# Rescheduling the per-graph side matmuls, start sums and one-hot work across the chunks of each step in the five-engine GNN kernel

A Trainium2 kernel in raw Bass, reviewed for correctness before it was run.

## The reference

~~~python
import numpy as np
import jax
import jax.numpy as jnp
def _softmax(x, axis=-1):
    return jax.nn.softmax(x, axis=axis)
def _gelu(x):
    return jax.nn.gelu(x, approximate=True)
def _silu(x):
    return jax.nn.silu(x)
def _sigmoid(x):
    return jax.nn.sigmoid(x)
def _layernorm(x, axis=-1, eps=1e-5):
    m = jnp.mean(x, axis=axis, keepdims=True)
    v = jnp.var(x, axis=axis, keepdims=True)
    return (x - m) / jnp.sqrt(v + eps)
def _scatter_add(tgt, idx, src, axis=0):
    return tgt.at[idx].add(src)
def _segment_sum(src, seg, n):
    return jax.ops.segment_sum(src, seg, n)
kernel_name = 'mk_adj_preln_d2_adj_64_eb52b3'
def setup_inputs(seed: int = 0):
    np.random.seed(seed)
    _w = jnp.asarray
    def _rec_inputs():
        import jax
        import jax.numpy as jnp
        _gk = jax.random.key(seed)
        x = -0.006082 + 1.001 * jax.random.normal(jax.random.fold_in(_gk, 1), (128, 128, 64), jnp.float32)
        _a = jax.random.bernoulli(jax.random.fold_in(_gk, 2), 0.0625, (128, 128, 128))
        _a = jnp.logical_or(_a, jnp.swapaxes(_a, -1, -2))
        _a = jnp.logical_or(_a, jnp.eye(128, dtype=bool))
        _af = _a.astype(jnp.float32)
        _af = _af * jax.random.uniform(jax.random.fold_in(_gk, 3), (128, 128, 128), jnp.float32, 0.05, 4.42607)
        adj = _af
        return x, adj
    x, adj = _rec_inputs()
    def _L0_gnn_setup():
        import jax, jax.numpy as jnp
        import numpy as np
        key = jax.random.key(seed)
        ks = jax.random.split(key, 6)
        B, N, F, H, O = (2, 512, 64, 192, 64)
        x = jax.random.normal(ks[0], (B, N, F), dtype=jnp.float32)
        adj = jax.random.normal(ks[1], (B, N, N), dtype=jnp.float32)
        W1 = jax.random.normal(ks[2], (2 * F, H), dtype=jnp.float32) * (1.0 / np.sqrt(2 * F))
        b1 = jax.random.normal(ks[3], (H,), dtype=jnp.float32) * 0.02
        W2 = jax.random.normal(ks[4], (H, O), dtype=jnp.float32) * (1.0 / np.sqrt(H))
        b2 = jax.random.normal(ks[5], (O,), dtype=jnp.float32) * 0.02
        return {'x': x, 'adj': adj, 'W1': W1, 'b1': b1, 'W2': W2, 'b2': b2}
    _L0_gnn_all = _L0_gnn_setup()
    _L0_gnn_in = {k: v for k, v in _L0_gnn_all.items() if k in ('W1', 'b1', 'W2', 'b2', )}
    del _L0_gnn_all
    def _L1_gnn_setup():
        import jax, jax.numpy as jnp
        import numpy as np
        B, N, F_IN, F_OUT = (32, 2048, 64, 64)
        key = jax.random.key(seed)
        k1, k2, k3 = jax.random.split(key, 3)
        vertices = jax.random.normal(k1, (B, N, F_IN), dtype=jnp.float32)
        g_mat = jax.random.uniform(k2, (B, N, N), dtype=jnp.float32)
        W = jax.random.normal(k3, (F_OUT, F_IN), dtype=jnp.float32) * (1.0 / np.sqrt(F_IN))
        return {'vertices': vertices, 'g_mat': g_mat, 'W': W}
    _L1_gnn_all = _L1_gnn_setup()
    _L1_gnn_in = {k: v for k, v in _L1_gnn_all.items() if k in ('W', )}
    del _L1_gnn_all
    return {
        "x": x,
        "adj": adj,
        "L0_gnn_W1": _L0_gnn_in["W1"],
        "L0_gnn_b1": _L0_gnn_in["b1"],
        "L0_gnn_W2": _L0_gnn_in["W2"],
        "L0_gnn_b2": _L0_gnn_in["b2"],
        "L1_gnn_W": _L1_gnn_in["W"],
    }
def reference(x, adj, L0_gnn_W1, L0_gnn_b1, L0_gnn_W2, L0_gnn_b2, L1_gnn_W):
    import jax
    import jax.numpy as jnp
    def _L0_gnn_ref(x, adj, W1, b1, W2, b2):
        import jax, jax.numpy as jnp
        import numpy as np
        F = x.shape[-1]
        mask = (adj > 0.0).astype(x.dtype)
        W1a, W1b = (W1[:F], W1[F:])
        xj_proj = x @ W1a
        diff = x[:, :, None, :] - x[:, None, :, :]
        h = jax.nn.relu(xj_proj[:, :, None, :] + diff @ W1b + b1)
        hm = jnp.einsum('bjkh,bjk->bjh', h, mask)
        deg = jnp.sum(mask, axis=-1)
        return hm @ W2 + deg[..., None] * b2
    def _L1_gnn_ref(vertices, g_mat, W):
        import jax, jax.numpy as jnp
        import numpy as np
        B, N, F_IN, F_OUT = (32, 2048, 64, 64)
        agg = jnp.einsum('bnm,bmf->bnf', g_mat, vertices)
        out = jnp.einsum('bnf,of->bno', agg, W)
        return out
    h = jnp.maximum(_layernorm(x, axis=-1), 0.0)
    x = x + _L0_gnn_ref(h, adj, L0_gnn_W1, L0_gnn_b1, L0_gnn_W2, L0_gnn_b2)
    h = jnp.maximum(_layernorm(x, axis=-1), 0.0)
    x = x + _L1_gnn_ref(h, adj, L1_gnn_W)
    return x
_drawn_inputs = setup_inputs
def setup_inputs(seed=0):
    import zlib
    import numpy as np
    out = dict(_drawn_inputs(seed))
    spreads = {}
    factors = {}
    for name, (base, spread) in spreads.items():
        noise = np.random.default_rng([zlib.crc32(name.encode()), seed]).standard_normal(out[name].shape)
        drawn = base * np.exp(spread * noise) if base else spread * noise
        out[name] = jnp.asarray(drawn.astype(out[name].dtype))
    for name, factor in factors.items():
        out[name] = (out[name] * factor).astype(out[name].dtype)
    return out
~~~

## The kernel before

This version passed the check below.

Parts that the change does not touch are left out, as marked.

~~~python
from contextlib import ExitStack
import concourse.bass as bass
from concourse import mybir
F32 = mybir.dt.float32
F16 = mybir.dt.float16
I32 = mybir.dt.int32
ALU = mybir.AluOpType
ACT = mybir.ActivationFunctionType
AX_X = mybir.AxisListType.X
EPS = 1e-5
SLOTS = 4
BANKS = 2
PER_BANK = SLOTS // BANKS
RING = 3
REGULAR = 4
CHUNKS = REGULAR + 1
COVERED = REGULAR * SLOTS
PARTS = 8
GROUP = 2
QUAD = 4
HOT_RING = 6
BODY = 6
STORE = 4
def gnn_kernel(nc, x, adjT, W1a, W1b, b1, W2, b2, W3T, CONSTS, out):
    N, B, F = x.shape
    H = W1a.shape[1]
    O = W2.shape[1]
    H2 = H - N
    ROW = PER_BANK * H
    PER_PART = B // PARTS
    QUADS = PER_PART // QUAD
    GROUPS = PARTS // GROUP
    LOOPED = (N - COVERED) // SLOTS
    SHIFT = SLOTS.bit_length() - 1
    assert N == 128 and B == N and F == O and N < H <= 256 and ROW <= 512 and 2 * H + 2 * O <= 512 and 4 * N <= 512
    assert BODY % 2 == 0 and CHUNKS * BODY % RING == 0 and REGULAR * BODY // 2 % HOT_RING == 0 and HOT_RING == REGULAR + 2 and 1 << SHIFT == SLOTS and QUADS + 2 <= RING * BANKS
    with ExitStack() as ctx:
        def sb(name, shape, dt=F32):
            return ctx.enter_context(nc.sbuf_tensor(name, shape, dt))
        def sem(name):
            return ctx.enter_context(nc.semaphore(name))
# ... lines 42 to 74 left out
        P = sb("P", [N, 2, H])
        PQ = sb("PQ", [N, 2, 2, 2 * H], F16)
# ... lines 77 to 108 left out
        ring = ctx.enter_context(nc.psum_tensor("ring", [N, RING, BANKS, 512], F32))
        prep = ctx.enter_context(nc.psum_tensor("prep", [N, 512], F32))
        post = ctx.enter_context(nc.psum_tensor("post", [N, 512], F32))
# ... lines 112 to 148 left out
        start_ready = sem("start_ready")
        onehot_ready = sem("onehot_ready")
        from_ready = sem("from_ready")
        owner_ready = sem("owner_ready")
# ... lines 153 to 164 left out
        half_ready = sem("half_ready")
        hm_ready = sem("hm_ready")
        half_row_ready = sem("half_row_ready")
        hm_row_ready = sem("hm_row_ready")
        hmT_ready = sem("hmT_ready")
        bias_ready = sem("bias_ready")
        xb_ready = sem("xb_ready")
        x1_ready = sem("x1_ready")
        stats2_ready = sem("stats2_ready")
        mv_ready = sem("mv_ready")
        ve2_ready = sem("ve2_ready")
        rstd2_ready = sem("rstd2_ready")
        neg2_ready = sem("neg2_ready")
        norm2_ready = sem("norm2_ready")
        h2_ready = sem("h2_ready")
        aggT_ready = sem("aggT_ready")
        y_ready = sem("y_ready")
        stored = sem("stored")
        HEAD, TAIL = 3, 4
        LATE = PARTS - 2
        def lead(step, lo=-HEAD, hi=0):
            for b in range(lo, hi):
                step(b, b % BODY)
        def graphs(eng, step):
            for b in range(BODY):
                step(b, b)
            rounds = (B - HEAD) // BODY
            with eng.Fori(1, rounds) as t:
                for u in range(BODY):
                    step(t * BODY + u, u)
            for b in range(rounds * BODY, B + TAIL):
                step(b, b % BODY)
        def exists(b):
            return not isinstance(b, int) or 0 <= b < B
        def first_graph(b):
            return isinstance(b, int) and b == 0
        def place(u, i):
            return (CHUNKS * u + i) % RING
        def hot_place(pair, i):
            return (REGULAR * pair + i) % HOT_RING
        def load(eng, which, b):
            return eng.value_load(loops[0:1, which, bass.ds(b, 1)], min_val=0,
                                  max_val=LOOPED * (1 if which else B))
        def has_loops(eng):
            return eng.snap(eng.value_load(any_loops[0:1, 0:1], min_val=0, max_val=B))
# ... lines 210 to 212 left out
        def wait_apart(eng, semaphore, value):
            if not isinstance(value, int):
                eng.reg_mov(until[eng.engine], value)
                eng.wait_ge(weights_ready, 1)
# ... lines 217 to 220 left out
        def _(sp):
            sp.dma_start(consts[:, :, :], CONSTS).then_inc(consts_in, 16)
            for g in range(PARTS):
                b = slice(g * PER_PART, (g + 1) * PER_PART)
                sp.dma_start(adj_all[:, b, :], adjT[:, b, :]).then_inc(adj_in[g], 16)
                sp.dma_start(x_all[:, b, :], x[:, b, :]).then_inc(x_in[g], 16)
            with sp.Fori(0, B // STORE) as t:
                sp.wait_ge(y_ready, t * STORE + STORE)
                b = bass.ds(t * STORE, STORE)
                sp.dma_start(out[:, b, :], x_all[:, b, :]).then_inc(stored, 16)
            sp.wait_ge(stored, 16 * B // STORE)
        @block.tensor
        def _(pe):
            def codes(g):
                pe.wait_ge(mask_ready, g + 1)
                for q in range(QUADS):
# ... lines 237 to 246 left out
                    for i in range(QUAD):
                        mask = mask_all[:, QUAD * quad + i, :]
                        last = nc.tensor.matmul(bank[QUADS + q % 2][:, i * N:(i + 1) * N], mask, coder, start=True, stop=True)
                    last.then_inc(codes_summed, 1)
            codes(0)
            pe.wait_ge(largest_ready, 1)
            nc.tensor.matmul(post[0:1, 0:F + 1], to_scale[0:F + 1, 0:1], ident[0:F + 1, 0:F + 1], start=True,
                             stop=True).then_inc(largest_seen, 1)
            pe.wait_ge(largest_ready, 2)
            nc.tensor.matmul(post[:, N:N + 1], ones_row[:, :], to_scale[0:1, 1:2], start=True, stop=True).then_inc(largest_seen, 1)
            with pe.Fori(1, LATE) as g:
                codes(g)
            pe.wait_ge(weights_ready, 2)
            def gather(to, parts, hot):
                for s in range(SLOTS):
                    dst = ring[:, to, s // PER_BANK, s % PER_BANK * H:(s % PER_BANK + 1) * H]
# ... lines 263 to 267 left out
            def step(b, u):
                main = exists(b)
                parts = PQ[:, u % 2]
                for i in range(CHUNKS):
                    if main:
                        if i == 0:
                            pe.wait_ge(pq_ready, b + 1)
                        if i < REGULAR:
                            if u % 2 == 0:
                                pe.wait_ge(onehot_ready, b * (REGULAR // 2) + i + 1)
                            hot = lambda s: onehot[:, hot_place(u // 2, i), s, u % 2, :]
                            pe.wait_ge(seeded, b * REGULAR + i + 1)
                        else:
                            pe.wait_ge(p_part_ready, b + 1)
                            pe.wait_ge(summed, b * REGULAR + 2)
                            for bank_ in range(BANKS):
                                for part in range(2):
                                    nc.tensor.matmul(ring[:, place(u, i), bank_, 0:ROW].rearrange("p (s h) -> p s h", h=H),
                                                     owner[:, u % 2, :],
                                                     parts[:, part, 0:H].unsqueeze(1).broadcast_to([N, PER_BANK, H]),
                                                     start=(part == 0), stop=False, skip_group_check=True)
                            pe.wait_ge(onehot_row_ready, b + 1)
                            hot = lambda s: onehot_row[:, s, :]
                        gather(place(u, i), parts, hot).then_inc(gathered, 1)
                    if i == 0 and main:
                        pe.wait_ge(owner_ready, b + 1)
                        if exists(b - 4):
                            pe.wait_ge(aggT_ready, b - 3)
                        elif exists(b - 2):
                            pe.wait_ge(hmT_ready, b - 1)
                        else:
                            pe.wait_ge(h1T_ready, b + 2)
                        own = owner[:, u % 2, :]
                        nc.tensor.matmul(code_row_ps, code_jk[:, b, :], own, start=True, stop=False)
                        nc.tensor.matmul(code_row_ps, first_code[:, bass.ds(b, 1)].broadcast_to([N, N]), own, start=False, stop=False)
                        nc.tensor.matmul(code_row_ps, ones_h[:, :], count_off[:, :], start=False, stop=True)
                        nc.tensor.matmul(ownerT_ps, own, ident_h[:, :], start=True, stop=True).then_inc(rows_summed, 1)
                    if i == 1:
                        if exists(b - 5):
                            pe.wait_ge(y_ready, b - 4)
                        elif exists(b):
                            pe.wait_ge(pq_ready, b + 1)
                        if exists(b + 1):
                            pe.wait_ge(h1T_ready, b + 2)
                            last = nc.tensor.matmul(pq_ps, h1T[:, :], w_pq[:, :], start=True, stop=True)
                        if exists(b - 2):
                            pe.wait_ge(hmT_ready, b - 1)
                            nc.tensor.matmul(out1_ps, hmT[:, 0, :], w2a[:, :], start=True, stop=False)
                            last = nc.tensor.matmul(out1_ps, hmT[0:H2, 1, :], w2b[:, :], start=False, stop=True)
                        if exists(b - 4):
                            pe.wait_ge(aggT_ready, b - 3)
                            last = nc.tensor.matmul(out2_ps, aggT[:, :], w3t[:, :], start=True, stop=True)
                        if exists(b + 1) or exists(b - 2) or exists(b - 4):
                            last.then_inc(mixed, 1)
                    if i == 3:
                        if main:
                            pe.wait_ge(rows_ready, b + 1)
                        if exists(b + 2):
                            pe.wait_ge(h1_ready, b + 3)
                            last = nc.tensor.matmul(h1T_ps, h1[:, u % 2, :], ident, start=True, stop=True)
                        if exists(b - 1):
                            pe.wait_ge(hm_ready, b)
                            pe.wait_ge(hm_row_ready, b)
                            hm, hm_row = acc[:, (u + 1) % 2, 0, 0:H], relu_row[:, 0, 0:H]
                            for k, h in enumerate((slice(0, N), slice(N, H))):
                                nc.tensor.matmul(hmT_ps[k], hm[:, h], ident, start=True, stop=False)
                                last = nc.tensor.matmul(hmT_ps[k], hm_row[:, h], ownerT[:, (u + 1) % 2, :], start=False, stop=True)
                        if exists(b - 3):
                            pe.wait_ge(h2_ready, b - 2)
                            last = nc.tensor.matmul(aggT_ps, h2[:, :], adj_all[:, b - 3, :], start=True, stop=True)
                        if exists(b + 2) or exists(b - 1) or exists(b - 3):
                            last.then_inc(transposed, 1)
                if main:
                    if first_graph(b):
                        some_loops.append(has_loops(nc.tensor))
                    with nc.tensor.If(some_loops[0] > 0):
                        first, n = load(nc.tensor, 0, b), load(nc.tensor, 1, b)
                        with nc.tensor.If(n > 0):
                            with nc.tensor.Fori(0, n) as k:
                                pe.wait_ge(onehot_loop_ready, first + k + 1)
                                pe.wait_ge(loop_seeded, first + k + 1)
                                gather(place(u, CHUNKS), parts, lambda s: onehot_row[:, s, :]).then_inc(loop_gathered, 1)
            lead(step, hi=-1)
            codes(LATE)
            lead(step, lo=-1)
            codes(LATE + 1)
            pe.wait_ge(rows_counted, 1)
            nc.tensor.matmul(tables[:, 0, :], ones[:, :], rows, start=True, stop=True)
            nc.tensor.matmul(tables[:, 1, :], rows, ones[:, :], start=True, stop=True).then_inc(rows_summed, 1)
            pe.wait_ge(owned_ready, 1)
            nc.tensor.matmul(tables[:, 2, :], upto, owned, start=True, stop=True)
            nc.tensor.matmul(tables[:, 3, :], too_many, before, start=True, stop=True).then_inc(owned_sums, 1)
            pe.wait_ge(code_kj_ready, B // QUAD)
            pe.wait_ge(late_codes_ready, (PARTS - LATE) * QUADS)
            for k in range(RING * BANKS - 1):
                nc.tensor.matmul(bank[k], ident_h[:, :], code_jk[:, 0:QUAD, :], start=True, stop=True)
            pe.wait_ge(tables_ready, 1)
            nc.tensor.matmul(bank[-1], ident_h[:, :], code_jk[:, 0:QUAD, :], start=True, stop=True).then_inc(ring_ready, 1)
            graphs(nc.tensor, step)
        @block.scalar
        def _(act):
            with nc.allow_non_contiguous_dma("small weights"):
                for dst, src in ((w_pq[0:F, 0:H], W1a), (w1b, W1b), (w_pq[F:F + 1, 0:H], b1)):
                    act.dma_start(dst, src).then_inc(first_weights_in, 16)
                for dst, src in ((w2a[:, :], W2[0:N, :]), (w2b[:, :], W2[N:H, :]), (w3t[:, :], W3T),
                                 (b2_rows[:, :], b2.partition_broadcast(N))):
                    act.dma_start(dst, src).then_inc(weights_in, 16)
            def codes(g):
                for q in range(QUADS):
                    quad = g * QUADS + q
                    b = bass.ds(QUAD * quad, QUAD)
                    wait_apart(act, codes_summed, quad + 1)
                    nc.scalar.copy(code_kj[:, b, :], bank[q].rearrange("p (b j) -> p b j", b=QUAD)).then_inc(code_kj_ready, 1)
                    if not isinstance(g, int) or g < LATE:
                        nc.scalar.copy(code_jk[:, b, :], bank[QUADS + q % 2].rearrange("p (b k) -> p b k", b=QUAD)).then_inc(code_jk_ready, 1)
            codes(0)
            with nc.scalar.Fori(1, LATE) as g:
                codes(g)
            def seed(to, src):
                dst = ring[:, to, :, 0:ROW].rearrange("p a (s h) -> p a s h", h=H)
                return nc.scalar.copy(dst, src.unsqueeze(1).unsqueeze(1).broadcast_to([N, BANKS, PER_BANK, H]))
            def start_sums(b):
                nc.scalar.activation(start[:, 0:H], pq_ps[:, 0:H], ACT.Relu, scale=spare[:, bass.ds(b, 1)]).then_inc(start_ready, 1)
            some_loops = []
            def step(b, u):
                main = exists(b)
                for i in range(CHUNKS):
                    if main and i < REGULAR:
                        if i == 0:
                            act.wait_ge(p_ready, b + 1)
                        if i in (0, 1) and exists(b - 1):
                            act.wait_ge(summed, b * REGULAR - 1 + i)
                        if i == 2 and exists(b - 1):
                            act.wait_ge(relu_row_ready, b)
                        if i == 3:
                            act.wait_ge(summed, b * REGULAR + 1)
                        seed(place(u, i), P[:, u % 2, :]).then_inc(seeded, 1)
                    if i == 0 and exists(b + 1):
                        act.wait_ge(transposed, b + 2)
                        if main:
                            act.wait_ge(mixed, b + 1)
                        nc.scalar.copy(h1T[0:F, :], h1T_ps).then_inc(h1T_ready, 1)
                    if i == 0 and exists(b - 2):
                        act.wait_ge(transposed, b + 2)
                        if exists(b - 3):
                            act.wait_ge(mixed, b + 1)
                        nc.scalar.copy(hmT[:, 0, :], hmT_ps[0])
                        nc.scalar.copy(hmT[0:H2, 1, :], hmT_ps[1]).then_inc(hmT_ready, 1)
                    if i == 0 and exists(b - 4):
                        act.wait_ge(transposed, b + 2)
                        if exists(b - 5):
                            act.wait_ge(mixed, b + 1)
                        nc.scalar.copy(aggT[:, :], aggT_ps).then_inc(aggT_ready, 1)
                    if i == 1 and exists(b - 1):
                        act.wait_ge(gathered, b * CHUNKS)
                        if exists(b - 2):
                            act.wait_ge(transposed, b + 2)
                        nc.scalar.activation(relu_row[:, :, :], ring[:, place(u, -1), :, 0:ROW], ACT.Relu).then_inc(relu_row_ready, 1)
                    if i == 2 and main:
                        act.wait_ge(rows_summed, b + 2)
                        if exists(b - 1):
                            act.wait_ge(onehot_row_ready, b)
                        nc.scalar.copy(code_row[:, :], code_row_ps)
                        if exists(b - 2):
                            act.wait_ge(transposed, b + 2)
                        nc.scalar.copy(ownerT[:, u % 2, :], ownerT_ps).then_inc(rows_ready, 1)
                    if i == 3 and exists(b + 1):
                        act.wait_ge(mixed, b + 2)
                        if exists(b - 1):
                            act.wait_ge(gathered, b * CHUNKS)
                        nc.scalar.copy(PQ[:, (u + 1) % 2, 0, :], pq_ps)
                        nc.scalar.copy(P[:, (u + 1) % 2, :], pq_ps[:, 0:H]).then_inc(p_ready, 1)
                        if main:
                            start_sums(b + 1)
                    if i == 4 and exists(b - 3):
                        k = (u + 1) % 2
                        wait_apart(act, norm2_ready, b - 2)
                        if exists(b - 4):
                            act.wait_ge(transposed, b + 2)
                        nc.scalar.activation(h2[:, :], x_all[:, b - 3, :], ACT.Relu, bias=shift2[:, k:k + 1],
                                             scale=rstd2[:, k:k + 1]).then_inc(h2_ready, 1)
                    if i == 4 and exists(b + 3):
                        if exists(b + 1):
                            act.wait_ge(transposed, b + 2)
                        nc.scalar.activation(h1[:, (u + 1) % 2, :], x_all[:, b + 3, :], ACT.Relu, bias=shift1[:, bass.ds(b + 3, 1)],
                                             scale=rstd1[:, bass.ds(b + 3, 1)]).then_inc(h1_ready, 1)
                if main:
                    if first_graph(b):
                        some_loops.append(has_loops(nc.scalar))
                    with nc.scalar.If(some_loops[0] > 0):
                        first, n = load(nc.scalar, 0, b), load(nc.scalar, 1, b)
                        with nc.scalar.If(n > 0):
                            act.wait_ge(summed, b * REGULAR + 3)
                            with nc.scalar.Fori(0, n) as k:
                                wait_apart(act, loop_summed, first + k + 1)
                                seed(place(u, CHUNKS), P[:, u % 2, :]).then_inc(loop_seeded, 1)
                            wait_apart(act, loop_summed, first + n + 1)
                            act.reg_mov(until[act.engine], first + n)
            act.wait_ge(norm1_ready, 1)
            lead(step, hi=-1)
            codes(LATE)
            lead(step, lo=-1)
            codes(LATE + 1)
            act.wait_ge(norm1_ready, GROUPS)
            act.wait_ge(tables_ready, 1)
            act.wait_ge(pq_ready, 1)
            start_sums(0)
            act.wait_ge(ring_ready, 1)
            graphs(nc.scalar, step)
        @block.vector
        def _(dve):
            done = [0]
            def chain(ins):
                done[0] += 1
                ins.then_inc(dve_step, 1)
                dve.wait_ge(dve_step, done[0])
            nc.vector.memset(ones[:, :], 1.0)
            nc.vector.memset(ones_row[:, :], 1.0)
            nc.vector.memset(half_power[:, :], -0.5)
            nc.vector.memset(ones_h[:, :], 1.0)
            nc.vector.memset(start[:, :], 0.0)
            nc.vector.memset(h1T[F:F + 1, :], 1.0).then_inc(loop_summed, 1)
            nc.vector.memset(w_pq[F:F + 1, H:2 * H], 0.0)
            dve.wait_ge(consts_in, 16)
            nc.vector.tensor_tensor(upto, before, ident, ALU.add)
            nc.vector.scalar_tensor_tensor(coder, before, 2.0, ident, ALU.mult, ALU.add)
            nc.vector.tensor_scalar(count_h[:, :], count, 1.0, None, ALU.mult)
            nc.vector.tensor_scalar(count_off[:, :], count[0:1, :], -2.0 * SLOTS, None, ALU.mult)
            nc.vector.tensor_scalar(ident_h[:, :], ident, 1.0, None, ALU.mult).then_inc(weights_ready, 1)
            def mask(g):
                b = slice(g * PER_PART, (g + 1) * PER_PART)
                dve.wait_ge(adj_in[g], 16)
                nc.vector.tensor_scalar(mask_all[:, b, :], adj_all[:, b, :], 0.0, None, ALU.is_gt).then_inc(mask_ready, 1)
            def scale():
                dve.wait_ge(first_weights_in, 16 * 3)
                nc.vector.tensor_scalar(w_pq[0:F, H:2 * H], w1b, -1.0, None, ALU.mult)
                chain(nc.vector.tensor_tensor(w_pq[0:F, 0:H], w_pq[0:F, 0:H], w1b, ALU.add))
                nc.vector.tensor_reduce(to_scale[0:F + 1, 0:1], w_pq[:, :], AX_X, ALU.max, apply_absolute_value=True).then_inc(largest_ready, 1)
                dve.wait_ge(largest_seen, 1)
                nc.vector.tensor_reduce(to_scale[0:1, 1:2], post[0:1, 0:F + 1], AX_X, ALU.max).then_inc(largest_ready, 1)
# ... lines 508 to 513 left out
                chain(nc.vector.tensor_scalar(to_scale_i[:, 3:4], to_scale_i[:, 3:4], float(-8 * exponent), None, ALU.add))
                nc.vector.tensor_scalar(w_pq[:, :], w_pq[:, :], to_scale[0:F + 1, 2:3], None, ALU.mult).then_inc(weights_ready, 1)
            def late_codes(g):
                for q in range(QUADS):
                    b = slice((g * QUADS + q) * QUAD, (g * QUADS + q + 1) * QUAD)
                    dve.wait_ge(codes_summed, g * QUADS + q + 1)
                    nc.vector.tensor_copy(code_jk[:, b, :], bank[QUADS + q % 2].rearrange("p (b k) -> p b k", b=QUAD)).then_inc(late_codes_ready, 1)
            def second_part(b, u):
                nc.vector.tensor_tensor(PQ[:, u % 2, 1, H:2 * H], pq_ps[:, H:2 * H], PQ[:, u % 2, 0, H:2 * H],
                                        ALU.subtract).then_inc(pq_ready, 1)
            m_even, m_odd, s_even, s_odd = (stats1[:, :, k] for k in (1, 4, 2, 5))
            for g in range(PARTS):
# ... lines 526 to 533 left out
                if g % GROUP < GROUP - 1:
                    continue
                last.then_inc(stats1_ready, 1)
                dve.wait_ge(stats1_ready, g // GROUP + 1)
                b = slice((g - GROUP + 1) * PER_PART, (g + 1) * PER_PART)
# ... lines 539 to 556 left out
            chain(nc.vector.tensor_copy(deg[:, :], edges_i))
            dve.wait_ge(p_ready, 1)
            second_part(0, 0)
            dve.wait_ge(rows_summed, 1)
            dve.wait_ge(rows_counted, 1)
# ... lines 562 to 564 left out
            dve.wait_ge(owned_ready, 1)
            chain(nc.vector.scalar_tensor_tensor(spare[:, :], owned, -float(SLOTS), deg[:, :], ALU.mult, ALU.add))
            chain(nc.vector.scalar_tensor_tensor(spare[:, :], fits, float(SLOTS * LOOPED), spare[:, :], ALU.mult, ALU.add))
            chain(nc.vector.tensor_scalar(spare[:, :], spare[:, :], -float(COVERED + SLOTS * LOOPED), -1.0 / BANKS, ALU.add, ALU.mult))
            nc.vector.tensor_scalar(loops[0:1, 1, :], fits[0:1, :], -float(LOOPED), float(LOOPED), ALU.mult, ALU.add)
            dve.wait_ge(owned_sums, 1)
# ... lines 571 to 574 left out
            nc.vector.tensor_scalar(first_code[:, :], first_row[:, :], 2.0 * SLOTS, None, ALU.mult).then_inc(tables_ready, 1)
            dve.wait_ge(tables_ready, 1)
            dve.wait_ge(norm1_ready, GROUPS)
            def hot(pair, u, i, s):
                return nc.vector.tensor_scalar(onehot[:, hot_place(u // 2, i), s, :, :], code_kj[:, bass.ds(2 * pair, 2), :],
                                               2.0 * (SLOTS * i + s) + 1.0, None, ALU.is_equal)
            def consume(u, to, first):
                so_far = start[:, :].unsqueeze(1).broadcast_to([N, BANKS, ROW]) if first else acc[:, u % 2]
                return nc.vector.scalar_tensor_tensor(acc[:, u % 2], ring[:, to, :, 0:ROW], 0.0, so_far, ALU.max,
                                                      ALU.subtract if first else ALU.add)
            some_loops = []
            def step(b, u):
                main = exists(b)
                at = bass.ds(b + 1, 1)
                for i in range(CHUNKS):
                    k = i if u % 2 == 0 else i - 1 + REGULAR
                    if (i > 0 if u % 2 else i < REGULAR) and exists(b - u % 2 + 2):
                        for s in range(k % 2 * 2, k % 2 * 2 + 2):
                            last = hot((b - u % 2) // 2 + 1, u - u % 2 + 2, k // 2, s)
                        if k % 2:
                            last.then_inc(onehot_ready, 1)
                    if main and i < REGULAR:
                        if i == 0:
                            dve.wait_ge(start_ready, b + 1)
                            if exists(b - 2):
                                dve.wait_ge(transposed, b + 2)
                        else:
                            dve.wait_ge(summed, b * REGULAR + i)
                        dve.wait_ge(gathered, b * CHUNKS + i + 1)
                        consume(u, place(u, i), i == 0).then_inc(summed, 1)
                    if i == 0 and exists(b + 1):
                        if main:
                            dve.wait_ge(owner_ready, b + 1)
                        nc.vector.tensor_scalar(from_first[:, :], count_h[:, :], first_row[:, at], None, ALU.is_ge).then_inc(from_ready, 1)
                    if i == 1 and exists(b + 1):
                        dve.wait_ge(from_ready, b + 2)
                        nc.vector.scalar_tensor_tensor(owner[:, (u + 1) % 2, :], count_h[:, :], end_row[:, at], from_first[:, :], ALU.is_lt,
                                                       ALU.mult).then_inc(owner_ready, 1)
                    if i == 2 and main:
                        dve.wait_ge(rows_ready, b + 1)
                        for s in range(SLOTS):
                            last = nc.vector.tensor_scalar(onehot_row[:, s, :], code_row[:, :], 2.0 * (COVERED + s) + 1.0, None,
                                                           ALU.is_equal)
                        last.then_inc(onehot_row_ready, 1)
                    if i == 3 and exists(b - 2):
                        dve.wait_ge(xb_ready, b - 1)
                        dve.wait_ge(mixed, b + 2)
                        if exists(b + 1):
                            dve.wait_ge(start_ready, b + 2)
                        nc.vector.tensor_tensor(x_all[:, b - 2, :], x_all[:, b - 2, :], out1_ps, ALU.add).then_inc(x1_ready, 1)
                    if i == 3 and main and exists(b + 1):
                        dve.wait_ge(start_ready, b + 2)
                        second_part(b + 1, u + 1)
                    if i == 3 and exists(b - 2):
                        wait_apart(dve, x1_ready, b - 1)
                        nc.vector.bn_stats(stats2[:, :], x_all[:, b - 2, :]).then_inc(stats2_ready, 1)
                    if i == 4 and exists(b - 4):
                        dve.wait_ge(mixed, b + 2)
                        nc.vector.tensor_tensor(x_all[:, b - 4, :], x_all[:, b - 4, :], out2_ps, ALU.add).then_inc(y_ready, 1)
                    if i == 4 and exists(b - 2):
                        wait_apart(dve, stats2_ready, b - 1)
                        nc.vector.bn_aggr(mv[:, u % 2, :], stats2[:, :]).then_inc(mv_ready, 1)
                if main:
                    if first_graph(b):
                        some_loops.append(has_loops(nc.vector))
                    with nc.vector.If(some_loops[0] > 0):
                        first, n = load(nc.vector, 0, b), load(nc.vector, 1, b)
                        with nc.vector.If(n > 0):
                            with nc.vector.Fori(0, n) as k:
                                edges = bass.ds(k * SLOTS + COVERED, SLOTS)
                                wait_apart(dve, summed, b * REGULAR + REGULAR)
                                dve.wait_ge(gathered, b * CHUNKS + CHUNKS)
                                nc.vector.tensor_scalar(loop_codes[:, :], count_h[:, edges], 2.0, 1.0, ALU.mult,
                                                        ALU.add).then_inc(loop_codes_ready, 1)
                                wait_apart(dve, loop_codes_ready, first + k + 1)
                                for s in range(SLOTS):
                                    last = nc.vector.tensor_scalar(onehot_row[:, s, :], code_kj[:, b, :],
                                                                   loop_codes[:, s:s + 1], None, ALU.is_equal)
                                last.then_inc(onehot_loop_ready, 1)
                                dve.wait_ge(loop_summed, first + k + 1)
                                dve.wait_ge(loop_gathered, first + k + 1)
                                consume(u, place(u, CHUNKS), False).then_inc(loop_summed, 1)
            lead(step)
            graphs(nc.vector, step)
        @block.gpsimd
        def _(pool):
            for g in range(GROUPS):
                b = slice(g * GROUP * PER_PART, (g + 1) * GROUP * PER_PART)
                pool.wait_ge(moments_ready, g + 1)
                nc.gpsimd.tensor_tensor(rstd1[:, b], mom[:, 3, b], half_power[:, :].broadcast_to([N, GROUP * PER_PART]),
# ... lines 665 to 668 left out
            def step(b, u):
                if exists(b - 1):
                    if first_graph(b - 1):
                        some_loops.append(has_loops(nc.gpsimd))
                    with nc.gpsimd.If(some_loops[0] > 0):
                        pool.wait_ge(loop_summed, load(nc.gpsimd, 0, b - 1) + load(nc.gpsimd, 1, b - 1) + 1)
                    pool.wait_ge(summed, b * REGULAR)
                    half = acc[:, (u + 1) % 2, 0, :]
                    nc.gpsimd.tensor_tensor(half, half, acc[:, (u + 1) % 2, 1, :], ALU.add).then_inc(half_ready, 1)
                    pool.wait_ge(half_ready, b)
                    nc.gpsimd.tensor_tensor(half[:, 0:H], half[:, 0:H], half[:, H:2 * H], ALU.add).then_inc(hm_ready, 1)
                if exists(b - 3):
                    k = (u + 1) % 2
# ... lines 682 to 693 left out
                if exists(b - 1):
                    pool.wait_ge(relu_row_ready, b)
                    half = relu_row[:, 0, :]
                    nc.gpsimd.tensor_tensor(half, half, relu_row[:, 1, :], ALU.add).then_inc(half_row_ready, 1)
                    pool.wait_ge(half_row_ready, b)
                    nc.gpsimd.tensor_tensor(half[:, 0:H], half[:, 0:H], half[:, H:2 * H], ALU.add).then_inc(hm_row_ready, 1)
                if exists(b + 1):
                    pool.wait_ge(p_ready, b + 2)
                    nc.gpsimd.tensor_tensor(PQ[:, (u + 1) % 2, 1, 0:H], P[:, (u + 1) % 2, :], PQ[:, (u + 1) % 2, 0, 0:H],
                                            ALU.subtract).then_inc(p_part_ready, 1)
                if exists(b - 1):
# ... lines 705 to 709 left out
                    wait_apart(pool, bias_ready, b)
                    nc.gpsimd.tensor_tensor(x_all[:, b - 1, :], x_all[:, b - 1, :], bias[:, :], ALU.add).then_inc(xb_ready, 1)
            lead(step)
            pool.wait_ge(tables_ready, 1)
            graphs(nc.gpsimd, step)
def kernel(x, adj, L0_gnn_W1, L0_gnn_b1, L0_gnn_W2, L0_gnn_b2, L1_gnn_W):
# ... lines 716 to 718 left out
    F = x.shape[2]
    N = x.shape[1]
# ... lines 721 to 733 left out
    args = [nc.dram_tensor(n + "_dram", a.shape, mybir.dt.from_np(a.dtype), kind="ExternalInput").ap()
            for n, a in arrays.items()]
    out = nc.dram_tensor("out_dram", arrays["x_nbf"].shape, F32, kind="ExternalOutput").ap()
# ... lines 737 to 740 left out
~~~

## The change

The change spreads the small per-graph work more evenly over the five chunks of a step. The tensor engine issues the two output products at chunk 0 and the projection at chunk 1. It then does the transpose of `h1` and the product of `h2` with `adj_all` at chunk 2 and the transposes of `hm` at chunk 3. `start_sums` reads the SBUF copy `P` instead of `pq_ps`, so the vector engine can take the projection as soon as `p_ready` arrives. One-hot generation moves behind each chunk's `consume`, and the first residual update moves to chunk 4 so that the critical accumulation and `second_part` run earlier.

~~~diff
--- before.py
+++ after.py
@@ -179,8 +179,9 @@
         h2_ready = sem("h2_ready")
         aggT_ready = sem("aggT_ready")
         y_ready = sem("y_ready")
         stored = sem("stored")
+        HOT_AT = (0, 1, 3, 4)
         HEAD, TAIL = 3, 4
         LATE = PARTS - 2
         def lead(step, lo=-HEAD, hi=0):
             for b in range(lo, hi):
@@ -301,43 +302,44 @@
                         nc.tensor.matmul(code_row_ps, code_jk[:, b, :], own, start=True, stop=False)
                         nc.tensor.matmul(code_row_ps, first_code[:, bass.ds(b, 1)].broadcast_to([N, N]), own, start=False, stop=False)
                         nc.tensor.matmul(code_row_ps, ones_h[:, :], count_off[:, :], start=False, stop=True)
                         nc.tensor.matmul(ownerT_ps, own, ident_h[:, :], start=True, stop=True).then_inc(rows_summed, 1)
-                    if i == 1:
+                    if i == 0:
                         if exists(b - 5):
                             pe.wait_ge(y_ready, b - 4)
                         elif exists(b):
                             pe.wait_ge(pq_ready, b + 1)
-                        if exists(b + 1):
-                            pe.wait_ge(h1T_ready, b + 2)
-                            last = nc.tensor.matmul(pq_ps, h1T[:, :], w_pq[:, :], start=True, stop=True)
                         if exists(b - 2):
                             pe.wait_ge(hmT_ready, b - 1)
                             nc.tensor.matmul(out1_ps, hmT[:, 0, :], w2a[:, :], start=True, stop=False)
                             last = nc.tensor.matmul(out1_ps, hmT[0:H2, 1, :], w2b[:, :], start=False, stop=True)
                         if exists(b - 4):
                             pe.wait_ge(aggT_ready, b - 3)
                             last = nc.tensor.matmul(out2_ps, aggT[:, :], w3t[:, :], start=True, stop=True)
-                        if exists(b + 1) or exists(b - 2) or exists(b - 4):
+                        if (exists(b - 2) or exists(b - 4)) and not exists(b + 1):
                             last.then_inc(mixed, 1)
-                    if i == 3:
+                    if i == 1 and exists(b + 1):
+                        pe.wait_ge(h1T_ready, b + 2)
+                        nc.tensor.matmul(pq_ps, h1T[:, :], w_pq[:, :], start=True, stop=True).then_inc(mixed, 1)
+                    if i == 2:
                         if main:
                             pe.wait_ge(rows_ready, b + 1)
                         if exists(b + 2):
                             pe.wait_ge(h1_ready, b + 3)
                             last = nc.tensor.matmul(h1T_ps, h1[:, u % 2, :], ident, start=True, stop=True)
-                        if exists(b - 1):
-                            pe.wait_ge(hm_ready, b)
-                            pe.wait_ge(hm_row_ready, b)
-                            hm, hm_row = acc[:, (u + 1) % 2, 0, 0:H], relu_row[:, 0, 0:H]
-                            for k, h in enumerate((slice(0, N), slice(N, H))):
-                                nc.tensor.matmul(hmT_ps[k], hm[:, h], ident, start=True, stop=False)
-                                last = nc.tensor.matmul(hmT_ps[k], hm_row[:, h], ownerT[:, (u + 1) % 2, :], start=False, stop=True)
                         if exists(b - 3):
                             pe.wait_ge(h2_ready, b - 2)
                             last = nc.tensor.matmul(aggT_ps, h2[:, :], adj_all[:, b - 3, :], start=True, stop=True)
-                        if exists(b + 2) or exists(b - 1) or exists(b - 3):
+                        if (exists(b + 2) or exists(b - 3)) and not exists(b - 1):
                             last.then_inc(transposed, 1)
+                    if i == 3 and exists(b - 1):
+                        pe.wait_ge(hm_ready, b)
+                        pe.wait_ge(hm_row_ready, b)
+                        hm, hm_row = acc[:, (u + 1) % 2, 0, 0:H], relu_row[:, 0, 0:H]
+                        for k, h in enumerate((slice(0, N), slice(N, H))):
+                            nc.tensor.matmul(hmT_ps[k], hm[:, h], ident, start=True, stop=False)
+                            last = nc.tensor.matmul(hmT_ps[k], hm_row[:, h], ownerT[:, (u + 1) % 2, :], start=False, stop=True)
+                        last.then_inc(transposed, 1)
                 if main:
                     if first_graph(b):
                         some_loops.append(has_loops(nc.tensor))
                     with nc.tensor.If(some_loops[0] > 0):
@@ -385,10 +387,11 @@
                 codes(g)
             def seed(to, src):
                 dst = ring[:, to, :, 0:ROW].rearrange("p a (s h) -> p a s h", h=H)
                 return nc.scalar.copy(dst, src.unsqueeze(1).unsqueeze(1).broadcast_to([N, BANKS, PER_BANK, H]))
-            def start_sums(b):
-                nc.scalar.activation(start[:, 0:H], pq_ps[:, 0:H], ACT.Relu, scale=spare[:, bass.ds(b, 1)]).then_inc(start_ready, 1)
+            def start_sums(b, u):
+                act.wait_ge(p_ready, b + 1)
+                nc.scalar.activation(start[:, 0:H], P[:, u % 2, :], ACT.Relu, scale=spare[:, bass.ds(b, 1)]).then_inc(start_ready, 1)
             some_loops = []
             def step(b, u):
                 main = exists(b)
                 for i in range(CHUNKS):
@@ -436,17 +439,17 @@
                         if exists(b - 1):
                             act.wait_ge(gathered, b * CHUNKS)
                         nc.scalar.copy(PQ[:, (u + 1) % 2, 0, :], pq_ps)
                         nc.scalar.copy(P[:, (u + 1) % 2, :], pq_ps[:, 0:H]).then_inc(p_ready, 1)
-                        if main:
-                            start_sums(b + 1)
                     if i == 4 and exists(b - 3):
                         k = (u + 1) % 2
                         wait_apart(act, norm2_ready, b - 2)
                         if exists(b - 4):
                             act.wait_ge(transposed, b + 2)
                         nc.scalar.activation(h2[:, :], x_all[:, b - 3, :], ACT.Relu, bias=shift2[:, k:k + 1],
                                              scale=rstd2[:, k:k + 1]).then_inc(h2_ready, 1)
+                    if i == 4 and main and exists(b + 1):
+                        start_sums(b + 1, u + 1)
                     if i == 4 and exists(b + 3):
                         if exists(b + 1):
                             act.wait_ge(transposed, b + 2)
                         nc.scalar.activation(h1[:, (u + 1) % 2, :], x_all[:, b + 3, :], ACT.Relu, bias=shift1[:, bass.ds(b + 3, 1)],
@@ -469,10 +472,9 @@
             lead(step, lo=-1)
             codes(LATE + 1)
             act.wait_ge(norm1_ready, GROUPS)
             act.wait_ge(tables_ready, 1)
-            act.wait_ge(pq_ready, 1)
-            start_sums(0)
+            start_sums(0, 0)
             act.wait_ge(ring_ready, 1)
             graphs(nc.scalar, step)
         @block.vector
         def _(dve):
@@ -586,14 +588,8 @@
             def step(b, u):
                 main = exists(b)
                 at = bass.ds(b + 1, 1)
                 for i in range(CHUNKS):
-                    k = i if u % 2 == 0 else i - 1 + REGULAR
-                    if (i > 0 if u % 2 else i < REGULAR) and exists(b - u % 2 + 2):
-                        for s in range(k % 2 * 2, k % 2 * 2 + 2):
-                            last = hot((b - u % 2) // 2 + 1, u - u % 2 + 2, k // 2, s)
-                        if k % 2:
-                            last.then_inc(onehot_ready, 1)
                     if main and i < REGULAR:
                         if i == 0:
                             dve.wait_ge(start_ready, b + 1)
                             if exists(b - 2):
@@ -601,8 +597,14 @@
                         else:
                             dve.wait_ge(summed, b * REGULAR + i)
                         dve.wait_ge(gathered, b * CHUNKS + i + 1)
                         consume(u, place(u, i), i == 0).then_inc(summed, 1)
+                    if i in HOT_AT and exists(b - u % 2 + 2):
+                        k = HOT_AT.index(i) + u % 2 * REGULAR
+                        for s in range(k % 2 * 2, k % 2 * 2 + 2):
+                            last = hot((b - u % 2) // 2 + 1, u - u % 2 + 2, k // 2, s)
+                        if k % 2:
+                            last.then_inc(onehot_ready, 1)
                     if i == 0 and exists(b + 1):
                         if main:
                             dve.wait_ge(owner_ready, b + 1)
                         nc.vector.tensor_scalar(from_first[:, :], count_h[:, :], first_row[:, at], None, ALU.is_ge).then_inc(from_ready, 1)
@@ -615,23 +617,23 @@
                         for s in range(SLOTS):
                             last = nc.vector.tensor_scalar(onehot_row[:, s, :], code_row[:, :], 2.0 * (COVERED + s) + 1.0, None,
                                                            ALU.is_equal)
                         last.then_inc(onehot_row_ready, 1)
-                    if i == 3 and exists(b - 2):
+                    if i == 3 and main and exists(b + 1):
+                        dve.wait_ge(p_ready, b + 2)
+                        second_part(b + 1, u + 1)
+                    if i == 4 and exists(b - 2):
                         dve.wait_ge(xb_ready, b - 1)
                         dve.wait_ge(mixed, b + 2)
                         if exists(b + 1):
-                            dve.wait_ge(start_ready, b + 2)
+                            dve.wait_ge(p_ready, b + 2)
                         nc.vector.tensor_tensor(x_all[:, b - 2, :], x_all[:, b - 2, :], out1_ps, ALU.add).then_inc(x1_ready, 1)
-                    if i == 3 and main and exists(b + 1):
-                        dve.wait_ge(start_ready, b + 2)
-                        second_part(b + 1, u + 1)
-                    if i == 3 and exists(b - 2):
-                        wait_apart(dve, x1_ready, b - 1)
-                        nc.vector.bn_stats(stats2[:, :], x_all[:, b - 2, :]).then_inc(stats2_ready, 1)
                     if i == 4 and exists(b - 4):
                         dve.wait_ge(mixed, b + 2)
                         nc.vector.tensor_tensor(x_all[:, b - 4, :], x_all[:, b - 4, :], out2_ps, ALU.add).then_inc(y_ready, 1)
+                    if i == 4 and exists(b - 2):
+                        wait_apart(dve, x1_ready, b - 1)
+                        nc.vector.bn_stats(stats2[:, :], x_all[:, b - 2, :]).then_inc(stats2_ready, 1)
                     if i == 4 and exists(b - 2):
                         wait_apart(dve, stats2_ready, b - 1)
                         nc.vector.bn_aggr(mv[:, u % 2, :], stats2[:, :]).then_inc(mv_ready, 1)
                 if main:
~~~

## The check

The check is the build for the chip, then a run in the instruction-level simulator with its race detector on. The run must end, and the outputs must be finite and agree with the reference within bounds. The ways it can end:

A. it passes
B. a data race: two accesses to the same memory (SBUF, PSUM or DRAM) that nothing orders, a PSUM bank conflict among them
C. a semaphore race: a wait that different increments can meet, or an increment or clear that is not ordered with a wait and can change what the wait sees
D. deadlock or hang: instructions wait on each other for ever, whether the build finds the cycle, the simulator stops, or the run times out
E. NaN or inf turns up in an output or on the way
F. wrong values: finite, but they differ from the reference by more than the check allows
G. a read of memory that was never written or still holds another tile's data, or an access out of bounds
H. the build refuses the kernel: no space, an operand or instruction that the hardware rules do not allow, or a check of the builder such as low-precision accumulation
I. the chip stops the program with an error

## The review, before the run

**The bank `prep`: least trust.** The placement lines are left out. The assertion `2 * H + 2 * O <= 512` and the paired waits indicate that `pq_ps`, `out1_ps` and `out2_ps` share this bank. PE writes all three, ACT copies `pq_ps`, and DVE reads `pq_ps` in `second_part`, `out1_ps` in the x1 add and `out2_ps` in the y add.

PE may overwrite the bank at step b only after the last reader of step b-1. The guard is unchanged: `if exists(b - 5): pe.wait_ge(y_ready, b - 4)` / `elif exists(b): pe.wait_ge(pq_ready, b + 1)`.

- For b >= 5 the y add is still the last DVE reader of step b-1, so `y_ready` covers everything.
- For b < 5 the guard is `pq_ready`. Before the change, DVE ran the x1 add and then `second_part`, so `pq_ready` also covered the x1 read. Now `second_part` runs at i == 3 and the x1 add at i == 4, after that increment.

At b = 3, DVE step 2 (i == 4) reads `out1_ps` for graph 0. PE step 3 (i == 0) writes `out1_ps` for graph 1. The waits PE passes before that write are:

- `pq_ready` 4: DVE step 2, i == 3, before the read.
- `owner_ready` 4: DVE step 2, i == 1.
- `seeded` 13: ACT step 3, which itself waits for `summed` 11 (DVE step 2, i == 2) and `p_ready` 4.
- `hmT_ready` 2: ACT step 3, through `transposed` 5 and `mixed` 4, both from PE step 2. Behind those stand `hm_ready` 2 and `hm_row_ready` 2 from the pool, which reach only DVE step 1.

None of these follows the x1 add. The next DVE signals after it are `x1_ready`, `stats2_ready`, `mv_ready` and `summed` 13, and PE waits for none of them here.

At b = 4 the case repeats with graph 1. `aggT_ready` 1 leads back through `h2_ready` 1 and `norm2_ready` 1 to `mv_ready` 1, which is graph 0 only. `onehot_ready` 9 is DVE step 2, i == 1.

So two prologue steps have an unordered PSUM write after read on the same bytes. Issuing `out1` at i == 0 instead of i == 1 also shortens the accidental distance. The PSUM page of the Trainium skill says the hardware does not arbitrate a PE write against a VectorE read of one bank and quadrant.

**ACT against DVE on `prep`.** ACT's last read is now the `P` copy carrying `p_ready`, because `start_sums` reads `P`. Both `second_part` and the x1 add wait for `p_ready, b + 2`. Safe.

**Counts.** `mixed` reaches b+2 at step b: at i == 1 for b = -1..126, and at i == 0 for 127..131. `transposed` reaches b+3: at i == 2 for -2..0, at i == 3 for 1..128, and at i == 2 for 129 and 130. Both match the old counts.

**The bank `post`.** PE waits for `rows_ready, b + 1` before the i == 2 writes. ACT reads the transposes at the next step after `transposed`. Without a main graph, `hmT_ready` and `aggT_ready` at i == 0 cover the earlier reads in the steps from 128 on, and at b = -1 the wait `h1T_ready, b + 2` at i == 1 covers ACT's read. Safe.

**`start`.** It is rewritten at ACT i == 4, after the i == 3 wait `summed, b * REGULAR + 1` (the first consume). DVE takes it with `start_ready, b + 1`. Counts agree, and `P[:, u % 2, :]` has the right parity.

**`onehot` ring.** Pair p+1 chunk 2 reuses the place of pair p chunk 0. It is written at the odd step after the consume that waited for `gathered` b*5+1. Chunk 3 reuses chunk 1's place, after b*5+2 or later. There are four increments per pair, as before.

**`hmT`, `aggT`, `h1T`.** ACT rewrites them after `mixed, b + 1`, which follows their matmuls. Safe.

**Deadlock.** PE i == 2 waits for `h2_ready, b - 2` from ACT i == 4 of the same step. ACT gets there needing `mixed` b+2, `rows_summed` b+2, `summed` b*4+1 and `norm2_ready` b-2, all available before PE i == 2. No cycle.

**Numerics.** `P` is F32 and copied from `pq_ps`, so the start sums are unchanged. Each accumulation group in `prep` closes before the next `start=True`.

**Builder.** `start_sums` adds a register-valued wait before an activation with a dynamic scale, as the `h1` activation already does.

Chances: A 7%, B 85%, C 2%, D 2%, E 0.5%, F 1.5%, G 0.5%, H 1%, I 0.5%

Forecast: B

## The result

The version failed with a data race.

~~~text
PsumBankConflict: PSUM bank conflict (core 0): PE WRITE(prep) and the earlier DVE READ(prep) both use PSUM bank 6, partitions 0-31, and nothing orders them: the earlier instruction is DVE instruction #291 and engine PE is only synchronized with DVE instructions through #288. Two engines may not access one 2048-byte PSUM bank within the same 32-partition quadrant at the same time, reads included and whether or not their bytes overlap (here partitions 0-127 on DVE and 0-127 on PE): the bank is one single-ported RAM per partition and the hardware does not arbitrate. On trn2 the NEFF runs to completion and NRT reports TRAINIUM_NC_ERROR_TYPE_PSUM_COLLISION (NRT_EXEC_COMPLETED_WITH_ERR, code 1004), a colliding read can return corrupted data and a colliding Activation or DVE write is mostly dropped; measured for every pairing of a PE write, an Activation read or write and a DVE read or write in one block, clean across quadrants and across banks. Order the two with a semaphore wait, or put them on different banks. (neuron-cc's scheduler fences such pairs, in a pass concourse does not run; Tile serializes the accesses to each PSUM bank.)
Prior Instruction I-5828 : DVE TensorTensor wait:S[p_ready]>=4 out=[dt.float32@x_all_set:[[8192, 128], [1, 64]]] in=[dt.float32@x_all_set:[[8192, 128], [1, 64]], dt.float32@prep_set+384:[[512, 128], [1, 64]]] op=AluOpType.add  update:S[x1_ready]++1
Current Instruction I-769 :  PE Matmult wait:S[hmT_ready]>=2 out=[dt.float32@prep_set+384:[[512, 128], [1, 64]]] in=[dt.float32@w2a_set:[[64, 128], [1, 64]], dt.float32@hmT_set:[[256, 128], [1, 128]]] start_tensor_calc=True stop_tensor_calc=False tile_size=(128, 128) tile_position=(0, 0) 
~~~

## The repair

A later version passed the same check. Against the failing version:

~~~diff
--- before.py
+++ after.py
@@ -300,18 +300,20 @@
                             pe.wait_ge(h1T_ready, b + 2)
                         own = owner[:, u % 2, :]
                         nc.tensor.matmul(code_row_ps, code_jk[:, b, :], own, start=True, stop=False)
                         nc.tensor.matmul(code_row_ps, first_code[:, bass.ds(b, 1)].broadcast_to([N, N]), own, start=False, stop=False)
                         nc.tensor.matmul(code_row_ps, ones_h[:, :], count_off[:, :], start=False, stop=True)
                         nc.tensor.matmul(ownerT_ps, own, ident_h[:, :], start=True, stop=True).then_inc(rows_summed, 1)
                     if i == 0:
                         if exists(b - 5):
                             pe.wait_ge(y_ready, b - 4)
+                        elif exists(b - 3):
+                            pe.wait_ge(x1_ready, b - 2)
                         elif exists(b):
                             pe.wait_ge(pq_ready, b + 1)
                         if exists(b - 2):
                             pe.wait_ge(hmT_ready, b - 1)
                             nc.tensor.matmul(out1_ps, hmT[:, 0, :], w2a[:, :], start=True, stop=False)
                             last = nc.tensor.matmul(out1_ps, hmT[0:H2, 1, :], w2b[:, :], start=False, stop=True)
                         if exists(b - 4):
                             pe.wait_ge(aggT_ready, b - 3)
                             last = nc.tensor.matmul(out2_ps, aggT[:, :], w3t[:, :], start=True, stop=True)
~~~

## Why

**The fault.** The bank `prep` holds `out1_ps` by the tool message and, as the assertion `2 * H + 2 * O <= 512` and the shared guard indicate, `pq_ps` and `out2_ps` too; the placement lines are left out. PE writes there, and DVE reads there in `second_part`, in the x1 add (`x_all[:, b - 2, :], out1_ps`) and in the y add. Before PE step b writes the bank again, it must know that DVE's last read of step b-1 has completed.

The guard for that was not changed: `if exists(b - 5): pe.wait_ge(y_ready, b - 4)`, then `elif exists(b): pe.wait_ge(pq_ready, b + 1)`. The second arm serves b < 5, where DVE step b-1 has no y add yet.

Before the change, DVE ran the x1 add ahead of `second_part` at i == 3. `second_part` increments `pq_ready`, so that count also vouched for the x1 read. The change put `second_part` at i == 3 and the x1 add under `if i == 4 and exists(b - 2):`. `pq_ready` now rises before the read it used to cover.

**The tool's two instructions.**
- The DVE add waits `p_ready` >= 4. Its wait is `p_ready, b + 2`, so this is DVE step 2, reading `out1_ps` of graph 0.
- The PE matmul waits `hmT_ready` >= 2. Its wait is `hmT_ready, b - 1`, so this is PE step 3, writing `out1_ps` for graph 1.
- Both name `prep_set+384`, so the bytes are the same as well as the bank.

PE step 3 has waited for `pq_ready` 4, which `second_part` of DVE step 2 gives. After it, DVE issues two one-hot instructions (i == 4 is in `HOT_AT`) and then the x1 add. If separate waits are not numbered, that puts the add three instructions after `second_part`, which is the distance between the message's #288 and #291. The numbering rule itself is not shown.

No other wait of PE closes the gap. `seeded` 13 leads to `summed` 11, and `owner_ready` 4 comes from i == 1 of DVE step 2.

Moving the PE product from i == 1 to i == 0 is not the cause. At i == 1, PE would add `seeded` 14, hence `summed` 12, which is the i == 3 consume and still before the x1 add. That placement with the new DVE order was not run.

By the same count, step 4 is open: `pq_ready` 5 precedes the x1 add of DVE step 3. The run stopped at step 3, so a conflict at step 4 was not run.

From step 5 on, including the `Fori` body, `y_ready` is used. The y add still follows the x1 add, so those steps are ordered.

**The repair.** Two lines, `elif exists(b - 3):` and `pe.wait_ge(x1_ready, b - 2)`, remove the fault. DVE step b-1 adds x1 for graph b-3, which brings `x1_ready` to b-2. The new arm therefore asks for 1 at step 3 and 2 at step 4, exactly the uncovered reads.

Steps 0 to 2 keep `pq_ready`, which suffices because no x1 add exists in DVE steps before 2. Losing the `pq_ready` wait from this arm at steps 3 and 4 costs nothing. PE already waits `pq_ready, b + 1` before chunk 0's gather, and the x1 add follows `second_part` in DVE order.

The wait stands ahead of all three products in PE order, so it also covers the later `pq_ps` write. This is a cure: the reader's own completion now releases the writer. No other line differs between the failing and the passing version.

## On a chip

It could do harm on a chip. The Trainium skill's PSUM page says that a PE write and a VectorE read of one bank and quadrant are not arbitrated, that the run ends with status 1004, and that a colliding read returns wrong data; the tool message gives the same status and says that such a read can return corrupted data. By the code, PE could also replace graph 0's product before DVE reads it, but whether the timing at step 3 or 4 would meet on silicon is not shown.

## The review in hindsight

The forecast was right, in letter, bank, buffer and step. What decided it was asking what each arm of the unchanged guard proves after the reorder: "Now `second_part` runs at i == 3 and the x1 add at i == 4, after that increment." The review then took b = 3 with numbers and traced each PE wait back to its DVE source, which excluded accidental ordering. The tool's pair, `p_ready` >= 4 against `hmT_ready` >= 2, is the pair it named.

Its remark that issuing `out1` at i == 0 "shortens the accidental distance" is harmless, but it leaves open whether the PE move was needed for the fault. Counting `seeded` 14 and `summed` 12 shows that it was not. Its second case, b = 4, is sound by the code but was never reached in the failing run.

## What to carry to other kernels

When instructions on one engine are reordered, list every semaphore increment that moved past a read, and check each wait on another engine that relied on that increment to vouch for the read. A guard with several arms must be checked arm by arm with the first few trip numbers, because the steady state can be ordered while the prologue is not. For PSUM, do this per bank and quadrant: on each engine that reads there, the last read must be ordered before the next write, directly or through a chain of waits.
